# A change to a kernel

A Trainium2 kernel in Tile for eight cores. Each change is traced through the code before it is run; then its result is given, and at the end why.

## The inputs

From the reference program:

~~~python
kernel_name = 'mk_seq_postln_d1_jaxref_r4_c9b5e2'
~~~

The reference program's inputs, by name, type and shape, before any split over the cores:

~~~text
L0_attn_x: bfloat16 [8, 2048, 256]
L0_attn_Wq: bfloat16 [256, 256]
L0_attn_bq: bfloat16 [256]
L0_attn_Wk: bfloat16 [256, 256]
L0_attn_bk: bfloat16 [256]
L0_attn_Wv: bfloat16 [256, 256]
L0_attn_bv: bfloat16 [256]
L0_attn_Wo: bfloat16 [256, 256]
L0_attn_bo: bfloat16 [256]
L0_attn_rw: bfloat16 [16, 16, 64]
L0_ffn_Wg: bfloat16 [256, 1024]
L0_ffn_bg: bfloat16 [1024]
L0_ffn_Wu: bfloat16 [256, 1024]
L0_ffn_bu: bfloat16 [1024]
L0_ffn_Wd: bfloat16 [1024, 256]
L0_ffn_bd: bfloat16 [256]
L0_ffn_Wq: bfloat16 [256, 512]
L0_ffn_keys: bfloat16 [4, 64, 2, 64]
L0_ffn_down_embed: bfloat16 [1024, 256]
L0_ffn_up_embed: bfloat16 [1024, 256]
~~~

## The kernel

This version passes the check below. Lines that stand in the diff are not repeated here, as marked.

~~~python
import concourse.bass as bass
import concourse.tile as tile
from concourse import mybir
from concourse.masks import make_identity
F32 = mybir.dt.float32
BF16 = mybir.dt.bfloat16
I32 = mybir.dt.int32
ALU = mybir.AluOpType
ACTF = mybir.ActivationFunctionType
AX = mybir.AxisListType
def input_shard_spec():
    return {"L0_attn_x": (("core_a", "core_b", "hbm"), None, None)}
def kernel(tc: tile.TileContext, ins: dict, outs: list) -> None:
    nc = tc.nc
    out = outs[0][:]
    x_in = ins["L0_attn_x"][:]
    A = lambda n: ins["L0_attn_" + n][:]
    Fi = lambda n: ins["L0_ffn_" + n][:]
    V, S, P, T = nc.vector, nc.scalar, nc.gpsimd, nc.tensor
    EPS = 1e-6
    LNEPS = 1e-5
    from contextlib import ExitStack
    with ExitStack() as st:
# ... lines 24 to 29 stand in the diff
        pa3 = pa_st.enter_context(tc.sbuf_pool(name="pa3", bufs=3))
        ps_mm = psum("ps_mm", 3)
        ps_y = psum("ps_y", 2)
# ... lines 33 to 38 stand in the diff
        wk = cp.tile([128, 2, 256], BF16, name="wk")
        wv = cp.tile([128, 2, 256], BF16, name="wv")
        wq = cp.tile([128, 2, 256], BF16, name="wq")
        wo = cp.tile([128, 2, 256], BF16, name="wo")
        rwl = pa.tile([128, 2, 64], BF16, name="rwl")
        brow = cp.tile([128, 2, 256], BF16, name="brow")
# ... lines 45 to 51 stand in the diff
        keys = pa.tile([128, 2, 128], BF16, name="keys")
        ident = cp.tile([128, 128], BF16, name="ident")
        make_identity(nc, ident[:])
        bvb = pa.tile([128, 256], BF16, name="bvb")
        V.memset(brow[:], 0.0)
        w2 = lambda a: a.rearrange("(c p) e -> p c e", p=128)
        vec = lambda a: a.rearrange("(c p) -> c p", p=128)
        ld = nc.sync.dma_start
        ld2 = nc.scalar.dma_start
        ld(out=x_sb[:, 0:4, :], in_=xv[:, 0:4, :])
        ld2(out=wk[:], in_=w2(A("Wk")))
        ld(out=bcol_in[18:20, :], in_=vec(A("bk")))
        ld2(out=bcol_in[16:18, :], in_=vec(A("bq")))
        ld(out=x_sb[:, 4:8, :], in_=xv[:, 4:8, :])
        ld2(out=rwl[:], in_=A("rw").rearrange("(c h) e f -> (h e) c f", c=2))
        ld(out=wv[:], in_=w2(A("Wv")))
        ld2(out=bcol_in[0:8, :], in_=vec(Fi("bg")))
        ld2(out=bcol_in[8:16, :], in_=vec(Fi("bu")))
        ld(out=x_sb[:, 8:12, :], in_=xv[:, 8:12, :])
        ld(out=wq[:], in_=w2(A("Wq")))
        ld(out=x_sb[:, 12:16, :], in_=xv[:, 12:16, :])
        ld(out=bvb[:], in_=A("bv").partition_broadcast(128))
        ld(out=wo[:], in_=w2(A("Wo")))
        ld(out=brow[0:1, 0, :], in_=A("bo").unsqueeze(0))
        ld(out=brow[0:1, 1, :], in_=Fi("bd").unsqueeze(0))
        ld(out=keys[:], in_=w2(Fi("keys").rearrange("h k p n -> (h k) (p n)")))
        for dc in range(2):
            src = Fi("Wq")[dc * 128:(dc + 1) * 128, :].rearrange("d (p h n) -> d p h n", p=2, h=4)
            for pp in range(2):
                ld(out=wfq[:, dc, :, pp, :], in_=src[:, pp])
        ld(out=de[:], in_=w2(Fi("down_embed")))
        ld(out=wg[:], in_=w2(Fi("Wg")))
        ld(out=wu[:], in_=w2(Fi("Wu")))
        ld(out=wd[:], in_=w2(Fi("Wd")))
        ld(out=ue[:], in_=w2(Fi("up_embed")))
        hm_i = cp.tile([128, 8], I32, name="hm_i")
        P.iota(hm_i[:], [[-16, 8]], base=0, channel_multiplier=1)
        hm1 = cp.tile([128, 8], BF16, name="hm1")
        hm = cp.tile([128, 8], BF16, name="hm")
        V.tensor_scalar(out=hm1[:], in0=hm_i[:], scalar1=0.0, scalar2=None, op0=ALU.is_ge)
        V.scalar_tensor_tensor(out=hm[:], in0=hm_i[:], scalar=15.0, in1=hm1[:], op0=ALU.is_le, op1=ALU.mult)
        rwb = cp.tile([128, 2, 8, 64], BF16, name="rwb")
        for c in range(2):
            V.tensor_tensor(out=rwb[:, c], in0=rwl[:, c].unsqueeze(1).to_broadcast([128, 8, 64]),
                            in1=hm[:].unsqueeze(2).to_broadcast([128, 8, 64]), op=ALU.mult)
        rwf = rwb[:].rearrange("p c h f -> p c (h f)")
        ones0 = cp.tile([128, 128], BF16, name="ones0")
        P.memset(ones0[:], 0.0)
        P.memset(ones0[0:1, :], 1.0)
        epsc = cp.tile([128, 128], BF16, name="epsc")
        P.memset(epsc[:], EPS)
        kvm = cp.tile([128, 8, 34], BF16, name="kvm")
        P.memset(kvm[:], 0.0)
        P.memset(kvm[0:64, :, 0:16], 1.0)
        P.memset(kvm[0:64, :, 32:33], 1.0)
        P.memset(kvm[64:128, :, 16:32], 1.0)
        P.memset(kvm[64:128, :, 33:34], 1.0)
        kio = cp.tile([128, 512], I32, name="kio")
        P.iota(kio[:], [[0, 8], [1, 64]], base=0, channel_multiplier=0)
        iotaJ = cp.tile([128, 128, 2], BF16, name="iotaJ")
        P.iota(iotaJ[:], [[1, 128], [0, 2]], base=0, channel_multiplier=0, allow_small_or_imprecise_dtypes=True)
        mhalf = cp.tile([128, 4], F32, name="mhalf")
        P.memset(mhalf[:], -0.5)
        iota8 = cp.tile([128, 8, 32], BF16, name="iota8")
        P.iota(iota8[:], [[1, 8], [0, 32]], base=0, channel_multiplier=0, allow_small_or_imprecise_dtypes=True)
        tokm = cp.tile([128, 4, 32], BF16, name="tokm")
# ... lines 118 to 244 stand in the diff
            V.bn_aggr(out=mv[:], in_=bst[:])
            rs = p3.tile([128, 1], F32, name="rs")
            P.tensor_scalar(out=mv[:, 1:2], in0=mv[:, 1:2], scalar1=LNEPS, scalar2=None, op0=ALU.add)
# ... lines 248 to 443 stand in the diff
~~~

## The check

Each version is built for the chip and then run in the instruction-level simulator with its race detector on. The run must end, and the outputs must be finite and agree with the reference within bounds. A version can fail by a data race, a semaphore race, a deadlock, NaN or inf, wrong values, a read of memory that it has not written, or a refusal by the build. The simulator fills memory that was never written with NaN and refuses most reads of bytes that still belong to an earlier tile. Tile gives a tile its slot at its first write; tiles of one tag take their slots in the order in which the code first writes them, while other ready work may be reordered; a deadlock over slots is found when the kernel is built.

## Change 1, to the kernel above

~~~diff
--- before.py
+++ after.py
@@ -24,6 +24,7 @@
         pool = lambda name, bufs: st.enter_context(tc.sbuf_pool(name=name, bufs=bufs))
         psum = lambda name, bufs: st.enter_context(tc.psum_pool(name=name, bufs=bufs))
         cp = pool("const", 1)
+        p1 = pool("p1", 1)
         p2 = pool("p2", 2)
         pa_st = ExitStack()
         pa = pa_st.enter_context(tc.sbuf_pool(name="pa", bufs=1))
@@ -33,6 +34,7 @@
         ps_sm = psum("ps_sm", 2)
         ps_g = psum("ps_g", 1)
         MM = lambda: ps_mm.tile([128, 512], F32, name="mm", tag="mm")
+        SM = lambda shape, dt, name: ps_sm.tile(shape, dt, name=name, tag="sm")
         YY = lambda: ps_y.tile([128, 512], F32, name="yy", tag="yy")
         x_sb = pa.tile([128, 16, 256], BF16, name="x_sb")
         xv = x_in[0].rearrange("(p t) d -> p t d", t=16)
@@ -45,7 +47,7 @@
         bcol_in = pa.tile([32, 128], BF16, name="bcol_in")
         wg = cp.tile([128, 2, 1024], BF16, name="wg")
         wu = cp.tile([128, 2, 1024], BF16, name="wu")
-        de = pa.tile([128, 8, 256], BF16, name="de")
+        de = cp.tile([128, 8, 256], BF16, name="de")
         ue = cp.tile([128, 8, 256], BF16, name="ue")
         wd = cp.tile([128, 8, 256], BF16, name="wd")
         wfq = pa.tile([128, 2, 4, 2, 64], BF16, name="wfq")
@@ -118,127 +120,138 @@
         P.memset(tokm[:], 0.0)
         for q in range(4):
             P.memset(tokm[32 * q:32 * q + 32, q, :], 1.0)
-        bct = ps_sm.tile([128, 32], BF16, name="bct", tag="sm")
-        T.transpose(bct[:, 0:20], bcol_in[0:20, :], ident[0:20, 0:20])
-        bcol = cp.tile([128, 20], F32, name="bcol")
-        V.tensor_copy(out=bcol[:], in_=bct[:, 0:20])
         BG = lambda c: bcol[:, c:c + 1]
         BU = lambda c: bcol[:, 8 + c:9 + c]
         BQ = lambda m: bcol[:, 16 + m:17 + m]
         BK = lambda m: bcol[:, 18 + m:19 + m]
-        onec = cp.tile([128, 1], BF16, name="onec")
-        P.memset(onec[:], 1.0)
         xT = cp.tile([128, 2, 2048], BF16, name="xT")
         vext = pa.tile([128, 16, 8, 34], BF16, name="vext")
         P.memset(vext[:, :, :, 32:34], 1.0)
-        kvx = ps_g.tile([128, 276], F32, name="kvx", tag="g")
-        kv = kvx[:, 0:272].rearrange("p (a b) -> p a b", b=34)
-        xs = kvx[:, 272:274]
-        def make_q(b):
+        bcol = cp.tile([128, 20], F32, name="bcol")
+        kvm2 = cp.tile([128, 8, 32], BF16, name="kvm2")
+        kvx = ps_g.tile([128, 8, 34], F32, name="kvx", tag="g")
+        deT = cp.tile([128, 2, 1024], BF16, name="deT")
+        keyT = cp.tile([128, 2, 128], BF16, name="keyT")
+        wfqT = cp.tile([128, 4, 256], BF16, name="wfqT")
+        wsim = cp.tile([128, 2, 512], BF16, name="wsim")
+        kvb = cp.tile([128, 8, 34], BF16, name="kvb")
+        dp = st.enter_context(tc.tile_pool(name="land", bufs=1, space=bass.MemoryType.DRAM))
+        every = [dp.tile([8, 128, 1024], BF16, name="every%d" % b) for b in range(3)]
+        lastland = [cp.tile([128, 8, 256], BF16, name="ll%d" % t) for t in range(4)]
+        ET = mybir.EngineType
+        qTs, qps = {}, {}
+        def q_chunks(b):
             bs = slice(b * 512, b * 512 + 512)
-            qT = p2.tile([128, 2, 512], BF16, name="qT")
-            for m in range(2):
+            def qT_piece(m):
+                if m == 0:
+                    qTs[b] = p2.tile([128, 2, 512], BF16, name="qT")
+                    qps[b] = p2.tile([128, 8, 512], BF16, name="qp")
                 pp = MM()
                 for dc in range(2):
                     T.matmul(pp[:], wq[:, dc, m * 128:m * 128 + 128], xT[:, dc, bs], start=dc == 0, stop=dc == 1)
-                S.activation(out=qT[:, m, :], in_=pp[:], func=ACTF.Identity, bias=BQ(m), scale=1.0)
-            qp = p2.tile([128, 8, 512], BF16, name="qp")
-            for pr in range(8):
+                S.activation(out=qTs[b][:, m, :], in_=pp[:], func=ACTF.Identity, bias=BQ(m), scale=1.0)
+            def qp_piece(pr):
                 m, r = pr // 4, pr % 4
                 pp = MM()
-                T.matmul(pp[:], rwf[:, m, r * 128:r * 128 + 128], qT[:, m, :], start=True, stop=True)
-                if b == 0 and r % 2:
-                    V.tensor_scalar(out=qp[:, pr, :], in0=pp[:], scalar1=0.0, scalar2=None, op0=ALU.max)
-                else:
-                    S.activation(out=qp[:, pr, :], in_=pp[:], func=ACTF.Relu)
-            return qp
-        for b in range(4):
+                T.matmul(pp[:], rwf[:, m, r * 128:r * 128 + 128], qTs[b][:, m, :], start=True, stop=True)
+                S.activation(out=qps[b][:, pr, :], in_=pp[:], func=ACTF.Relu)
+            return [lambda m=m: qT_piece(m) for m in range(2)] + [lambda p=p: qp_piece(p) for p in range(8)]
+        def x_transpose(b):
             bs = slice(b * 512, b * 512 + 512)
-            tp = ps_sm.tile([128, 2, 512], BF16, name="tp", tag="sm")
+            tp = SM([128, 2, 512], BF16, "tp")
             for t in range(4):
                 for dc in range(2):
                     T.transpose(tp[:, dc, t * 128:t * 128 + 128], x_sb[:, 4 * b + t, dc * 128:dc * 128 + 128], ident[:])
-            V.tensor_copy(out=xT[:, :, bs], in_=tp[:])
-            kT = pa3.tile([128, 2, 512], BF16, name="kT")
+            S.copy(out=xT[:, :, bs], in_=tp[:])
+        kTs = {}
+        def k_proj(b, m):
+            bs = slice(b * 512, b * 512 + 512)
+            if m == 0:
+                kTs[b] = pa.tile([128, 2, 512], BF16, name="kT%d" % (b % 2))
+            pp = YY()
+            for dc in range(2):
+                T.matmul(pp[:], wk[:, dc, m * 128:m * 128 + 128], xT[:, dc, bs], start=dc == 0, stop=dc == 1)
+            S.activation(out=kTs[b][:, m, :], in_=pp[:], func=ACTF.Identity, bias=BK(m), scale=1.0)
+        def v_pair(tt0):
+            vp = YY()
+            for u in range(2):
+                for dc in range(2):
+                    T.matmul(vp[:, u * 256:u * 256 + 256], xT[:, dc, (tt0 + u) * 128:(tt0 + u) * 128 + 128], wv[:, dc, :],
+                             start=dc == 0, stop=dc == 1)
+            S.activation(out=vext[:, tt0:tt0 + 2, :, 0:32].rearrange("p t a b -> p (t a) b"),
+                         in_=vp[:].rearrange("p (a b) -> p a b", b=32), func=ACTF.Copy)
+        kpts = {}
+        def k_feat(tt):
+            b, t = tt // 4, tt % 4
+            kpts[tt] = pa3.tile([128, 2, 4, 128], BF16, name="kpt")
             for m in range(2):
-                kp_ = YY()
+                pp = MM()
+                T.matmul(pp[:], kTs[b][:, m, t * 128:t * 128 + 128], rwf[:, m, :], start=True, stop=True)
+                V.tensor_scalar(out=kpts[tt][:, m].rearrange("p r f -> p (r f)"), in0=pp[:], scalar1=0.0, scalar2=EPS,
+                                op0=ALU.max, op1=ALU.add)
+        def kv_acc(tt):
+            for pr in range(8):
+                T.matmul(kvx[:, pr, :], kpts[tt][:, pr // 4, pr % 4, :], vext[:, tt, pr, :],
+                         start=(tt == 0 and pr == 0), stop=tt == 15, skip_group_check=True)
+        with tc.manual_schedule(engines={ET.PE, ET.Activation, ET.DVE}):
+            x_transpose(0)
+            bct = SM([128, 32], BF16, "bct")
+            T.transpose(bct[:, 0:20], bcol_in[0:20, :], ident[0:20, 0:20])
+            V.tensor_copy(out=bcol[:], in_=bct[:, 0:20])
+            k_proj(0, 0)
+            k_proj(0, 1)
+            q0 = q_chunks(0)
+            for tt in range(16):
+                b = tt // 4
+                if tt % 2 == 0:
+                    v_pair(tt)
+                if b < 3:
+                    if tt % 4 == 1:
+                        x_transpose(b + 1)
+                    elif tt % 4 == 2:
+                        k_proj(b + 1, 0)
+                    elif tt % 4 == 3:
+                        k_proj(b + 1, 1)
+                else:
+                    for _ in range(2):
+                        q0.pop(0)()
+                k_feat(tt)
+                if tt >= 2:
+                    kv_acc(tt - 2)
+            V.tensor_tensor(out=kvm2[:], in0=bvb[:].rearrange("p (a b) -> p a b", b=32), in1=kvm[:, :, 0:32], op=ALU.mult)
+            kv_acc(14)
+            q0.pop(0)()
+            kv_acc(15)
+            q0.pop(0)()
+            t1 = pa.tile([128, 8, 32], F32, name="t1")
+            V.tensor_tensor(out=t1[:], in0=kvm2[:], in1=kvx[:, :, 32:33].to_broadcast([128, 8, 32]), op=ALU.mult)
+            kvf = pa.tile([128, 8, 34], F32, name="kvf")
+            V.tensor_tensor(out=kvf[:], in0=kvx[:], in1=kvm[:], op=ALU.mult)
+            V.tensor_tensor(out=kvb[:, :, 0:32], in0=kvf[:, :, 0:32], in1=t1[:], op=ALU.add)
+            V.tensor_copy(out=kvb[:, :, 32:34], in_=kvf[:, :, 32:34])
+            tp = SM([128, 2, 128], BF16, "tp3")
+            for c in range(2):
+                T.transpose(tp[:, c, :], keys[:, c, :], ident[:])
+            S.copy(out=keyT[:], in_=tp[:])
+            tp = SM([128, 4, 256], BF16, "tp4")
+            for h in range(4):
                 for dc in range(2):
-                    T.matmul(kp_[:], wk[:, dc, m * 128:m * 128 + 128], xT[:, dc, bs], start=dc == 0, stop=dc == 1)
-                S.activation(out=kT[:, m, :], in_=kp_[:], func=ACTF.Identity, bias=BK(m), scale=1.0)
-            for t2 in range(2):
-                vp = YY()
-                for u in range(2):
-                    tt = 4 * b + 2 * t2 + u
-                    for dc in range(2):
-                        T.matmul(vp[:, u * 256:u * 256 + 256], xT[:, dc, tt * 128:tt * 128 + 128], wv[:, dc, :],
-                                 start=dc == 0, stop=dc == 1)
-                tt0 = 4 * b + 2 * t2
-                S.activation(out=vext[:, tt0:tt0 + 2, :, 0:32].rearrange("p t a b -> p (t a) b"),
-                             in_=vp[:].rearrange("p (a b) -> p a b", b=32), func=ACTF.Copy)
-                for u in range(2):
-                    tt = tt0 + u
-                    kpt = pa3.tile([128, 2, 4, 128], BF16, name="kpt")
-                    for m in range(2):
-                        pp = MM()
-                        tk = (2 * t2 + u) * 128
-                        T.matmul(pp[:], kT[:, m, tk:tk + 128], rwf[:, m, :], start=True, stop=True)
-                        o = kpt[:, m].rearrange("p r f -> p (r f)")
-                        if m == 0 or tt % 8 == 0:
-                            V.tensor_scalar(out=o, in0=pp[:], scalar1=0.0, scalar2=None, op0=ALU.max)
-                        else:
-                            S.activation(out=o, in_=pp[:], func=ACTF.Relu)
-                    for pr in range(8):
-                        T.matmul(kv[:, pr, :], kpt[:, pr // 4, pr % 4, :], vext[:, tt, pr, :],
-                                 start=(tt == 0 and pr == 0), stop=False, skip_group_check=True)
-                    for dc in range(2):
-                        T.matmul(xs[:, dc:dc + 1], x_sb[:, tt, dc * 128:dc * 128 + 128], onec[:],
-                                 start=False, stop=(tt == 15), skip_group_check=True)
-        qp0 = make_q(0)
-        xse = pa.tile([128, 2, 128], BF16, name="xse")
-        V.tensor_scalar(out=xse[:], in0=xs.unsqueeze(2).to_broadcast([128, 2, 128]), scalar1=EPS, scalar2=None, op0=ALU.mult)
-        for dc in range(2):
-            T.matmul(kv[:, :, 0:32], xse[:, dc, :], wv[:, dc, :], start=False, stop=dc == 1, skip_group_check=True)
-        ksm = pa.tile([128, 8], F32, name="ksm")
-        V.tensor_scalar(out=ksm[:], in0=kv[:, :, 32], scalar1=EPS * 2048, scalar2=None, op0=ALU.add)
-        t1 = pa.tile([128, 8, 32], F32, name="t1")
-        V.tensor_tensor(out=t1[:], in0=bvb[:].rearrange("p (a b) -> p a b", b=32),
-                        in1=ksm[:].unsqueeze(2).to_broadcast([128, 8, 32]), op=ALU.mult)
-        kvf = pa.tile([128, 8, 34], F32, name="kvf")
-        V.tensor_tensor(out=kvf[:, :, 0:32], in0=kv[:, :, 0:32], in1=t1[:], op=ALU.add)
-        V.tensor_copy(out=kvf[:, :, 32:34], in_=ksm[:].unsqueeze(2).to_broadcast([128, 8, 2]))
-        kvb = cp.tile([128, 8, 34], BF16, name="kvb")
-        V.tensor_tensor(out=kvb[:], in0=kvf[:], in1=kvm[:], op=ALU.mult)
-        deT = cp.tile([128, 2, 1024], BF16, name="deT")
-        for dc in range(2):
-            tp = ps_sm.tile([128, 8, 128], BF16, name="tp2", tag="sm")
-            for c in range(8):
-                T.transpose(tp[:, c, :], de[:, c, dc * 128:dc * 128 + 128], ident[:])
-            V.tensor_copy(out=deT[:, dc, :], in_=tp[:].rearrange("p a b -> p (a b)"))
-        keyT = cp.tile([128, 2, 128], BF16, name="keyT")
-        tp = ps_sm.tile([128, 2, 128], BF16, name="tp3", tag="sm")
-        for c in range(2):
-            T.transpose(tp[:, c, :], keys[:, c, :], ident[:])
-        V.tensor_copy(out=keyT[:], in_=tp[:])
-        wfqT = pa.tile([128, 4, 256], BF16, name="wfqT")
-        tp = ps_sm.tile([128, 4, 256], BF16, name="tp4", tag="sm")
-        for h in range(4):
-            for dc in range(2):
-                T.transpose(tp[:, h, dc * 128:dc * 128 + 128], wfq[:, dc, h].rearrange("d p n -> d (p n)"), ident[:])
-        V.tensor_copy(out=wfqT[:], in_=tp[:])
-        wsim = cp.tile([128, 2, 512], BF16, name="wsim")
-        for dc in range(2):
-            for pp in range(2):
-                wp = MM()
-                for h in range(4):
-                    T.matmul(wp[:, h * 64:h * 64 + 64], wfqT[pp * 64:pp * 64 + 64, h, dc * 128:dc * 128 + 128],
-                             keyT[pp * 64:pp * 64 + 64, h // 2, (h % 2) * 64:(h % 2) * 64 + 64], start=True, stop=True)
-                S.copy(out=wsim[:, dc, pp * 256:pp * 256 + 256], in_=wp[:, 0:256])
-        dp = st.enter_context(tc.tile_pool(name="land", bufs=1, space=bass.MemoryType.DRAM))
-        every = [dp.tile([8, 128, 1024], BF16, name="every%d" % b) for b in range(3)]
-        lastland = [cp.tile([128, 8, 256], BF16, name="ll%d" % t) for t in range(4)]
+                    T.transpose(tp[:, h, dc * 128:dc * 128 + 128], wfq[:, dc, h].rearrange("d p n -> d (p n)"), ident[:])
+            S.copy(out=wfqT[:], in_=tp[:])
+        def wsim_part(dc, pp):
+            wp = MM()
+            for h in range(4):
+                T.matmul(wp[:, h * 64:h * 64 + 64], wfqT[pp * 64:pp * 64 + 64, h, dc * 128:dc * 128 + 128],
+                         keyT[pp * 64:pp * 64 + 64, h // 2, (h % 2) * 64:(h % 2) * 64 + 64], start=True, stop=True)
+            S.copy(out=wsim[:, dc, pp * 256:pp * 256 + 256], in_=wp[:, 0:256])
+        def deT_part(dc, half):
+            tp = ps_mm.tile([128, 4, 128], BF16, name="tp2", tag="mm")
+            for c in range(4):
+                T.transpose(tp[:, c, :], de[:, half * 4 + c, dc * 128:dc * 128 + 128], ident[:])
+            S.copy(out=deT[:, dc, half * 512:half * 512 + 512], in_=tp[:].rearrange("p a b -> p (a b)"))
         pa_st.close()
         p3 = st.enter_context(tc.sbuf_pool(name="p3", bufs=3, reuse_waits="tile"))
-        def ln_tile(yp, dst):
+        def ln_stats(yp):
             bst = p3.tile([128, 6], F32, name="bst")
             V.bn_stats(out=bst[:], in_=yp)
             mv = p3.tile([128, 2], F32, name="mv")
@@ -248,196 +261,286 @@
             P.tensor_tensor(out=rs[:], in0=mv[:, 1:2], in1=mhalf[:, 0:1], op=ALU.pow)
             nm = p3.tile([128, 1], F32, name="nm")
             P.tensor_scalar(out=nm[:], in0=mv[:, 0:1], scalar1=rs[:], scalar2=-1.0, op0=ALU.mult, op1=ALU.mult)
-            S.activation(out=dst, in_=yp, func=ACTF.Identity, scale=rs[:], bias=nm[:])
-        def stage1(b, qp):
-            ob = p2.tile([128, 4, 256], BF16, name="obf")
-            for t in range(4):
-                at = ps_sm.tile([128, 8, 34], F32, name="at", tag="sm")
-                T.matmul(at[:], epsc[:], kvb[:], start=True, stop=False, skip_group_check=True)
-                for pr in range(8):
-                    T.matmul(at[:, pr, :], qp[:, pr, t * 128:t * 128 + 128], kvb[:, pr, :], start=False, stop=pr == 7,
-                             skip_group_check=True)
-                nr = p3.tile([128, 8, 2], F32, name="nr")
-                V.tensor_scalar(out=nr[:], in0=at[:, :, 32:34], scalar1=EPS, scalar2=None, op0=ALU.add)
-                rn = p3.tile([128, 8, 2], F32, name="rn")
-                V.reciprocal(out=rn[:], in_=nr[:])
-                V.tensor_tensor(out=ob[:, t, :].rearrange("p (a h d) -> p a h d", a=8, h=2),
-                                in0=at[:, :, 0:32].rearrange("p a (h d) -> p a h d", h=2),
-                                in1=rn[:].unsqueeze(3).to_broadcast([128, 8, 2, 16]), op=ALU.mult)
-            oT = p2.tile([128, 2, 512], BF16, name="oT")
-            x1 = p2.tile([128, 4, 256], BF16, name="x1")
-            x1T = p2.tile([128, 2, 512], BF16, name="x1T")
-            for t in range(4):
-                ts = slice(t * 128, t * 128 + 128)
-                gs = slice(b * 512 + t * 128, b * 512 + t * 128 + 128)
-                tp = ps_sm.tile([128, 2, 128], BF16, name="tpo", tag="sm")
-                for dc in range(2):
-                    T.transpose(tp[:, dc, :], ob[:, t, dc * 128:dc * 128 + 128], ident[:])
-                S.copy(out=oT[:, :, ts], in_=tp[:])
-                yp = YY()
-                yp = yp[:, 0:256]
-                for dc in range(2):
-                    T.matmul(yp, oT[:, dc, ts], wo[:, dc, :], start=dc == 0, stop=False)
-                T.matmul(yp, ones0[:], brow[:, 0, :], start=False, stop=False)
-                for dc in range(2):
-                    T.matmul(yp[:, dc * 128:dc * 128 + 128], xT[:, dc, gs], ident[:], start=False, stop=dc == 1)
-                ln_tile(yp, x1[:, t, :])
-                tp = ps_sm.tile([128, 2, 128], BF16, name="tpo", tag="sm")
-                for dc in range(2):
-                    T.transpose(tp[:, dc, :], x1[:, t, dc * 128:dc * 128 + 128], ident[:])
-                S.copy(out=x1T[:, :, ts], in_=tp[:])
-            return x1T
-        def topk(b, x1T):
-            tv = p2.tile([128, 2, 16, 8], F32, name="tv")
-            for t in range(4):
-                sp = ps_sm.tile([128, 512], F32, name="sim", tag="sm")
-                for dc in range(2):
-                    T.matmul(sp[:], x1T[:, dc, t * 128:t * 128 + 128], wsim[:, dc, :], start=dc == 0, stop=dc == 1)
-                pk = p3.tile([128, 512], I32, name="pk")
-                V.scalar_tensor_tensor(out=pk[:], in0=sp[:].bitcast(I32), scalar=-64, in1=kio[:],
-                                       op0=ALU.bitwise_and, op1=ALU.bitwise_or)
-                pkf = pk[:].bitcast(F32)
-                for pp in range(2):
-                    for h in range(4):
-                        V.max(out=tv[:, pp, t * 4 + h, :], in_=pkf[:, (pp * 4 + h) * 64:(pp * 4 + h) * 64 + 64])
+            return rs, nm
+        class Blk:
+            pass
+        blk = [Blk() for _ in range(4)]
+        def A1(b, t):
+            B = blk[b]
+            if t == 0:
+                B.ob = p2.tile([128, 4, 256], BF16, name="obf")
+                B.oT = p2.tile([128, 2, 512], BF16, name="oT")
+                B.x1 = p2.tile([128, 4, 256], BF16, name="x1")
+                B.x1T = p2.tile([128, 2, 512], BF16, name="x1T")
+                B.tv = p2.tile([128, 2, 16, 8], F32, name="tv")
+                B.yp, B.ln = {}, {}
+            qp = qps[b]
+            at = SM([128, 8, 34], F32, "at")
+            T.matmul(at[:], epsc[:], kvb[:], start=True, stop=False, skip_group_check=True)
+            for pr in range(8):
+                T.matmul(at[:, pr, :], qp[:, pr, t * 128:t * 128 + 128], kvb[:, pr, :], start=False, stop=pr == 7,
+                         skip_group_check=True)
+            nr = p3.tile([128, 8, 2], F32, name="nr")
+            V.tensor_scalar(out=nr[:], in0=at[:, :, 32:34], scalar1=EPS, scalar2=None, op0=ALU.add)
+            rn = p3.tile([128, 8, 2], F32, name="rn")
+            V.reciprocal(out=rn[:], in_=nr[:])
+            V.tensor_tensor(out=B.ob[:, t, :].rearrange("p (a h d) -> p a h d", a=8, h=2),
+                            in0=at[:, :, 0:32].rearrange("p a (h d) -> p a h d", h=2),
+                            in1=rn[:].unsqueeze(3).to_broadcast([128, 8, 2, 16]), op=ALU.mult)
+        def A2(b, t):
+            B = blk[b]
+            tp = SM([128, 2, 128], BF16, "tpo")
+            for dc in range(2):
+                T.transpose(tp[:, dc, :], B.ob[:, t, dc * 128:dc * 128 + 128], ident[:])
+            S.copy(out=B.oT[:, :, t * 128:t * 128 + 128], in_=tp[:])
+        def A3(b, t):
+            B = blk[b]
+            gs = slice(b * 512 + t * 128, b * 512 + t * 128 + 128)
+            yp = YY()[:, 0:256]
+            T.matmul(yp, ones0[:], brow[:, 0, :], start=True, stop=False)
+            for dc in range(2):
+                T.matmul(yp[:, dc * 128:dc * 128 + 128], xT[:, dc, gs], ident[:], start=False, stop=False)
+            for dc in range(2):
+                T.matmul(yp, B.oT[:, dc, t * 128:t * 128 + 128], wo[:, dc, :], start=False, stop=dc == 1)
+            B.yp[t] = yp
+            B.ln[t] = ln_stats(yp)
+        def A3b(b, t):
+            B = blk[b]
+            rs, nm = B.ln[t]
+            S.activation(out=B.x1[:, t, :], in_=B.yp[t], func=ACTF.Identity, scale=rs[:], bias=nm[:])
+        def A4(b, t):
+            B = blk[b]
+            tp = SM([128, 2, 128], BF16, "tpo")
+            for dc in range(2):
+                T.transpose(tp[:, dc, :], B.x1[:, t, dc * 128:dc * 128 + 128], ident[:])
+            S.copy(out=B.x1T[:, :, t * 128:t * 128 + 128], in_=tp[:])
+        def A5(b, t):
+            B = blk[b]
+            sp = SM([128, 512], F32, "sim")
+            for dc in range(2):
+                T.matmul(sp[:], B.x1T[:, dc, t * 128:t * 128 + 128], wsim[:, dc, :], start=dc == 0, stop=dc == 1)
+            pk = p3.tile([128, 512], I32, name="pk")
+            V.scalar_tensor_tensor(out=pk[:], in0=sp[:].bitcast(I32), scalar=-64, in1=kio[:],
+                                   op0=ALU.bitwise_and, op1=ALU.bitwise_or)
+            pkf = pk[:].bitcast(F32)
+            for pp in range(2):
+                for h in range(4):
+                    V.max(out=B.tv[:, pp, t * 4 + h, :], in_=pkf[:, (pp * 4 + h) * 64:(pp * 4 + h) * 64 + 64])
+        def A_step(b, k, mid=None):
+            if 0 <= k - 3 < 4:
+                A3b(b, k - 3)
+            if 0 <= k < 4:
+                A1(b, k)
+            if 0 <= k - 1 < 4:
+                A2(b, k - 1)
+            if 0 <= k - 2 < 4:
+                A3(b, k - 2)
+            if mid is not None:
+                mid()
+            if 0 <= k - 3 < 4:
+                A4(b, k - 3)
+            if 0 <= k - 4 < 4:
+                A5(b, k - 4)
+        SEGS = [(0, 1, 8, 0), (1, 2, 4, 8), (2, 4, 2, 12), (4, 8, 1, 16)]
+        def K1(b):
+            B = blk[b]
+            tv = B.tv
             ti = p2.tile([128, 2, 16, 8], I32, name="ti")
             V.tensor_scalar(out=ti[:], in0=tv[:].bitcast(I32), scalar1=63, scalar2=None, op0=ALU.bitwise_and)
-            cv = p2.tile([128, 16, 20], F32, name="cv")
-            ci = p2.tile([128, 16, 20], F32, name="ci")
-            cj = p2.tile([128, 16, 20], I32, name="cj")
-            segs = [(0, 1, 8, 0), (1, 2, 4, 8), (2, 4, 2, 12), (4, 8, 1, 16)]
-            for (a0, a1, nb, off) in segs:
+            B.cv = p2.tile([128, 16, 20], F32, name="cv")
+            for (a0, a1, nb, off) in SEGS:
                 na = a1 - a0
                 shp = [128, 16, na, nb]
-                o4 = lambda tl: tl[:, :, off:off + na * nb].rearrange("p g (a b) -> p g a b", a=na)
-                xa = lambda tl: tl[:, 0, :, a0:a1].unsqueeze(3).to_broadcast(shp)
-                yb = lambda tl: tl[:, 1, :, 0:nb].unsqueeze(2).to_broadcast(shp)
-                V.tensor_tensor(out=o4(cv), in0=xa(tv), in1=yb(tv), op=ALU.add)
+                V.tensor_tensor(out=B.cv[:, :, off:off + na * nb].rearrange("p g (a b) -> p g a b", a=na),
+                                in0=tv[:, 0, :, a0:a1].unsqueeze(3).to_broadcast(shp),
+                                in1=tv[:, 1, :, 0:nb].unsqueeze(2).to_broadcast(shp), op=ALU.add)
+            ci = p2.tile([128, 16, 20], F32, name="ci")
             tx = p2.tile([128, 16, 8], F32, name="tx")
             P.tensor_scalar(out=tx[:], in0=ti[:, 0], scalar1=64.0, scalar2=None, op0=ALU.mult)
             ty = p2.tile([128, 16, 8], F32, name="ty")
             P.tensor_copy(out=ty[:], in_=ti[:, 1])
-            for (a0, a1, nb, off) in segs:
+            for (a0, a1, nb, off) in SEGS:
                 na = a1 - a0
                 shp = [128, 16, na, nb]
                 P.tensor_tensor(out=ci[:, :, off:off + na * nb].rearrange("p g (a b) -> p g a b", a=na),
                                 in0=tx[:, :, a0:a1].unsqueeze(3).to_broadcast(shp),
                                 in1=ty[:, :, 0:nb].unsqueeze(2).to_broadcast(shp), op=ALU.add)
-            P.tensor_scalar(out=cj[:], in0=ci[:], scalar1=1023.0, scalar2=None, op0=ALU.min)
+            B.cj = p2.tile([128, 16, 20], I32, name="cj")
+            P.tensor_scalar(out=B.cj[:], in0=ci[:], scalar1=1023.0, scalar2=None, op0=ALU.min)
+        def K2(b):
+            B = blk[b]
             cpk = p2.tile([128, 16, 20], I32, name="cpk")
-            V.scalar_tensor_tensor(out=cpk[:], in0=cv[:].bitcast(I32), scalar=-1024, in1=cj[:],
+            V.scalar_tensor_tensor(out=cpk[:], in0=B.cv[:].bitcast(I32), scalar=-1024, in1=B.cj[:],
                                    op0=ALU.bitwise_and, op1=ALU.bitwise_or)
-            sel = p2.tile([128, 16, 8], F32, name="sel")
+            B.sel = p2.tile([128, 16, 8], F32, name="sel")
             for g in range(16):
-                V.max(out=sel[:, g, :], in_=cpk[:, g, :].bitcast(F32))
+                V.max(out=B.sel[:, g, :], in_=cpk[:, g, :].bitcast(F32))
             df = p2.tile([128, 16, 8], F32, name="df")
-            V.tensor_tensor(out=df[:], in0=sel[:], in1=sel[:, :, 0:1].to_broadcast([128, 16, 8]), op=ALU.subtract)
-            ex = p2.tile([128, 16, 8], F32, name="ex")
-            S.activation(out=ex[:], in_=df[:], func=ACTF.Exp)
-            sm = p2.tile([128, 16], F32, name="smx")
-            V.tensor_reduce(out=sm[:], in_=ex[:], axis=AX.X, op=ALU.add)
-            rc = p2.tile([128, 16], F32, name="rc")
-            V.reciprocal(out=rc[:], in_=sm[:])
-            pb = p2.tile([128, 16, 8], BF16, name="pb")
-            V.tensor_tensor(out=pb[:], in0=ex[:], in1=rc[:].unsqueeze(2).to_broadcast([128, 16, 8]), op=ALU.mult)
+            V.tensor_tensor(out=df[:], in0=B.sel[:], in1=B.sel[:, :, 0:1].to_broadcast([128, 16, 8]), op=ALU.subtract)
+            B.ex = p2.tile([128, 16, 8], F32, name="ex")
+            S.activation(out=B.ex[:], in_=df[:], func=ACTF.Exp)
+        def K3(b):
+            B = blk[b]
+            si = B.sel[:].rearrange("p a b -> p (a b)").bitcast(I32)
             li = p2.tile([128, 128], I32, name="li")
-            V.tensor_scalar(out=li[:], in0=sel[:].rearrange("p a b -> p (a b)").bitcast(I32), scalar1=127, scalar2=None,
-                            op0=ALU.bitwise_and)
+            V.tensor_scalar(out=li[:], in0=si, scalar1=127, scalar2=None, op0=ALU.bitwise_and)
             hi = p2.tile([128, 128], I32, name="hi")
-            V.tensor_scalar(out=hi[:], in0=sel[:].rearrange("p a b -> p (a b)").bitcast(I32), scalar1=7, scalar2=7,
-                            op0=ALU.logical_shift_right, op1=ALU.bitwise_and)
+            V.tensor_scalar(out=hi[:], in0=si, scalar1=7, scalar2=7, op0=ALU.logical_shift_right, op1=ALU.bitwise_and)
             lb = p2.tile([128, 128], BF16, name="lb")
             V.tensor_copy(out=lb[:], in_=li[:])
             hb = p2.tile([128, 128], BF16, name="hb")
             V.tensor_copy(out=hb[:], in_=hi[:])
-            lT = p2.tile([128, 4, 32], BF16, name="lT")
+            B.lT = p2.tile([128, 4, 32], BF16, name="lT")
             hT = p2.tile([128, 4, 32], BF16, name="hT")
+            V.transpose(B.lT[:].rearrange("p a b -> p (a b)"), lb[:])
+            V.transpose(hT[:].rearrange("p a b -> p (a b)"), hb[:])
+            sm = p2.tile([128, 16], F32, name="smx")
+            V.tensor_reduce(out=sm[:], in_=B.ex[:], axis=AX.X, op=ALU.add)
+            rc = p2.tile([128, 16], F32, name="rc")
+            V.reciprocal(out=rc[:], in_=sm[:])
+            pb = p2.tile([128, 16, 8], BF16, name="pb")
+            V.tensor_tensor(out=pb[:], in0=B.ex[:], in1=rc[:].unsqueeze(2).to_broadcast([128, 16, 8]), op=ALU.mult)
             pT = p2.tile([128, 4, 32], BF16, name="pT")
-            V.transpose(lT[:].rearrange("p a b -> p (a b)"), lb[:])
-            V.transpose(hT[:].rearrange("p a b -> p (a b)"), hb[:])
             V.transpose(pT[:].rearrange("p a b -> p (a b)"), pb[:].rearrange("p a b -> p (a b)"))
-            X = p2.tile([128, 4, 8, 32], BF16, name="X")
-            V.tensor_tensor(out=X[:], in0=hT[:].unsqueeze(2).to_broadcast([128, 4, 8, 32]),
+            B.X = p2.tile([128, 4, 8, 32], BF16, name="X")
+            V.tensor_tensor(out=B.X[:], in0=hT[:].unsqueeze(2).to_broadcast([128, 4, 8, 32]),
                             in1=iota8[:].unsqueeze(1).to_broadcast([128, 4, 8, 32]), op=ALU.is_equal)
-            pm = p2.tile([128, 4, 4, 32], BF16, name="pm")
-            P.tensor_tensor(out=pm[:], in0=pT[:].unsqueeze(2).to_broadcast([128, 4, 4, 32]),
+            B.pm = p2.tile([128, 4, 4, 32], BF16, name="pm")
+            P.tensor_tensor(out=B.pm[:], in0=pT[:].unsqueeze(2).to_broadcast([128, 4, 4, 32]),
                             in1=tokm[:].unsqueeze(1).to_broadcast([128, 4, 4, 32]), op=ALU.mult)
-            return lT, X, pm
-        def onehots(t, lT, X, pm):
+            B.Y, B.XP = {}, {}
+        def onehot(b, t):
+            B = blk[b]
             Y = p3.tile([128, 16, 128, 2], BF16, name="Y")
-            lv = lT[:, t, :].rearrange("p (a b) -> p a b", b=2).unsqueeze(2)
+            lv = B.lT[:, t, :].rearrange("p (a b) -> p a b", b=2).unsqueeze(2)
             for hh in range(2):
                 hs = slice(8 * hh, 8 * hh + 8)
                 V.tensor_tensor(out=Y[:, hs], in0=lv[:, hs].to_broadcast([128, 8, 128, 2]),
                                 in1=iotaJ[:].unsqueeze(1).to_broadcast([128, 8, 128, 2]), op=ALU.is_equal)
             XP = p3.tile([128, 8, 4, 32], BF16, name="XP")
-            V.tensor_tensor(out=XP[:], in0=X[:, t].unsqueeze(2).to_broadcast([128, 8, 4, 32]),
-                            in1=pm[:, t].unsqueeze(1).to_broadcast([128, 8, 4, 32]), op=ALU.mult)
-            return Y, XP
-        def stage3(b, x1T, ids):
-            hid = p2.tile([128, 8, 512], BF16, name="hid")
-            Sz = p2.tile([128, 8, 512], BF16, name="Sz")
+            V.tensor_tensor(out=XP[:], in0=B.X[:, t].unsqueeze(2).to_broadcast([128, 8, 4, 32]),
+                            in1=B.pm[:, t].unsqueeze(1).to_broadcast([128, 8, 4, 32]), op=ALU.mult)
+            B.Y[t], B.XP[t] = Y, XP
+        def guz(b, c):
+            B = blk[b]
+            if c == 0:
+                B.hid = p1.tile([128, 8, 512], BF16, name="hid")
+                B.Sz = p2.tile([128, 8, 512], BF16, name="Sz")
+                B.ot = p2.tile([128, 4, 256], BF16, name="ot")
+                B.y2, B.ln2, B.Pt = {}, {}, {}
+            cs_ = slice(c * 128, c * 128 + 128)
+            x1T = B.x1T
+            gp = MM()
+            for dc in range(2):
+                T.matmul(gp[:], wg[:, dc, cs_], x1T[:, dc, :], start=dc == 0, stop=dc == 1)
+            sg = p3.tile([128, 512], BF16, name="sg")
+            S.activation(out=sg[:], in_=gp[:], func=ACTF.Silu, bias=BG(c), scale=1.0)
+            up = MM()
+            for dc in range(2):
+                T.matmul(up[:], wu[:, dc, cs_], x1T[:, dc, :], start=dc == 0, stop=dc == 1)
+            us = p3.tile([128, 512], BF16, name="us")
+            S.activation(out=us[:], in_=up[:], func=ACTF.Identity, bias=BU(c), scale=1.0)
+            P.tensor_tensor(out=B.hid[:, c, :], in0=us[:], in1=sg[:], op=ALU.mult)
+            zp = MM()
+            for dc in range(2):
+                T.matmul(zp[:], deT[:, dc, cs_], x1T[:, dc, :], start=dc == 0, stop=dc == 1)
+            S.activation(out=B.Sz[:, c, :], in_=zp[:], func=ACTF.Silu)
+        def Ghalf(b, t, hh):
+            B = blk[b]
+            if hh == 0:
+                B.Pt[t] = p2.tile([128, 8, 4, 2, 16], BF16, name="Pt")
+            G = ps_g.tile([128, 8, 4, 16], F32, name="G", tag="g")
+            for s in range(16):
+                g = hh * 16 + s
+                T.matmul(G[:, :, :, s], B.Y[t][:, g // 2, :, g % 2], B.XP[t][:, :, :, g], start=True, stop=True)
+            Szv = B.Sz[:].rearrange("p c (t q h s) -> p c t q h s", t=4, q=4, h=2)
+            V.tensor_tensor(out=B.Pt[t][:, :, :, hh, :], in0=G[:], in1=Szv[:, :, t, :, hh, :], op=ALU.mult)
+        def y2_mlp(b, t):
+            B = blk[b]
+            ts = slice(t * 128, t * 128 + 128)
+            yp = YY()[:, 0:256]
+            T.matmul(yp, ones0[:], brow[:, 1, :], start=True, stop=False)
+            for dc in range(2):
+                T.matmul(yp[:, dc * 128:dc * 128 + 128], B.x1T[:, dc, ts], ident[:], start=False, stop=False)
             for c in range(8):
-                cs_ = slice(c * 128, c * 128 + 128)
-                gp = MM()
-                for dc in range(2):
-                    T.matmul(gp[:], wg[:, dc, cs_], x1T[:, dc, :], start=dc == 0, stop=dc == 1)
-                sg = p3.tile([128, 512], BF16, name="sg")
-                S.activation(out=sg[:], in_=gp[:], func=ACTF.Silu, bias=BG(c), scale=1.0)
-                up = MM()
-                for dc in range(2):
-                    T.matmul(up[:], wu[:, dc, cs_], x1T[:, dc, :], start=dc == 0, stop=dc == 1)
-                us = p3.tile([128, 512], BF16, name="us")
-                S.activation(out=us[:], in_=up[:], func=ACTF.Identity, bias=BU(c), scale=1.0)
-                P.tensor_tensor(out=hid[:, c, :], in0=us[:], in1=sg[:], op=ALU.mult)
-                zp = MM()
-                for dc in range(2):
-                    T.matmul(zp[:], deT[:, dc, cs_], x1T[:, dc, :], start=dc == 0, stop=dc == 1)
-                S.activation(out=Sz[:, c, :], in_=zp[:], func=ACTF.Silu)
-            Szv = Sz[:].rearrange("p c (t q h s) -> p c t q h s", t=4, q=4, h=2)
-            ot = p2.tile([128, 4, 256], BF16, name="ot")
+                T.matmul(yp, B.hid[:, c, ts], wd[:, c, :], start=False, stop=False)
+            B.y2[t] = yp
+        def y2_exp(b, t):
+            B = blk[b]
+            yp = B.y2[t]
+            for c in range(8):
+                T.matmul(yp, B.Pt[t][:, c].rearrange("p q h s -> p (q h s)"), ue[:, c, :], start=False, stop=c == 7)
+            B.ln2[t] = ln_stats(yp)
+        def ln2_apply(b, t):
+            B = blk[b]
+            rs, nm = B.ln2[t]
+            S.activation(out=B.ot[:, t, :], in_=B.y2[t], func=ACTF.Identity, scale=rs[:], bias=nm[:])
+        grp = [list(range(8))]
+        def send(b):
+            B = blk[b]
+            with tc.collective(replica_groups=grp, shared_outs=[every[b][:]], sems=1) as cc:
+                (recv,) = cc.sems
+                inc = cc.remote_dma_broadcast_einops(every[b][:], B.ot[:].rearrange("p t d -> p (t d)"), remote_sem=recv,
+                                                     repeat="R p f -> S R p f")
+                cc.wait_inc(recv, inc, acquire=[every[b][:]])
+            ld(out=out.rearrange("r (p t) d -> r p t d", t=16)[:, :, 4 * b:4 * b + 4, :].rearrange("r p t d -> r p (t d)"),
+               in_=every[b][:])
+        def run(f):
+            if f is not None:
+                f()
+        with tc.manual_schedule(engines={ET.PE, ET.Activation, ET.DVE, ET.Pool}):
+            q1 = q_chunks(1)
+            prep = [lambda: wsim_part(0, 0), lambda: wsim_part(0, 1), lambda: wsim_part(1, 0), lambda: wsim_part(1, 1),
+                    lambda: deT_part(0, 0), lambda: deT_part(1, 0), lambda: deT_part(0, 1), lambda: deT_part(1, 1)]
+            for k in range(8):
+                def mid(k=k):
+                    prep[k]()
+                    q1.pop(0)()
+                    if k >= 6:
+                        q1.pop(0)()
+                A_step(0, k, mid)
+            for b in range(4):
+                for k in range(8):
+                    def mid(k=k):
+                        guz(b, k)
+                        if b == 0:
+                            run({0: lambda: K1(0), 1: lambda: K2(0), 2: lambda: K3(0)}.get(k))
+                            run({4: lambda: onehot(0, 0), 5: lambda: onehot(0, 1), 7: lambda: onehot(0, 2)}.get(k))
+                        else:
+                            run({1: lambda: onehot(b, 0), 3: lambda: onehot(b, 1), 5: lambda: onehot(b, 2)}.get(k))
+                    if b < 3:
+                        A_step(b + 1, k, mid)
+                    else:
+                        mid()
+                    if b > 0 and k == 1:
+                        send(b - 1)
+                qn = q_chunks(b + 2) if b < 2 else []
+                if b == 3:
+                    lastcc = tc.collective(replica_groups=grp, shared_outs=[l[:] for l in lastland], sems=4)
+                    cc = lastcc.__enter__()
+                for t in range(4):
+                    Ghalf(b, t, 0)
+                    y2_mlp(b, t)
+                    if t == 0:
+                        onehot(b, 3)
+                    Ghalf(b, t, 1)
+                    for _ in range(3):
+                        if qn:
+                            qn.pop(0)()
+                    if t > 0:
+                        ln2_apply(b, t - 1)
+                        if b == 3:
+                            inc = cc.remote_dma_broadcast_einops(lastland[t - 1][:], blk[b].ot[:, t - 1, :],
+                                                                 remote_sem=cc.sems[t - 1], repeat="R p f -> S p R f")
+                            cc.wait_inc(cc.sems[t - 1], inc, acquire=[lastland[t - 1][:]])
+                    y2_exp(b, t)
+                    if b < 3:
+                        run({0: lambda: K1(b + 1), 1: lambda: K2(b + 1), 2: lambda: K3(b + 1)}.get(t))
+                ln2_apply(b, 3)
+                if b == 3:
+                    inc = cc.remote_dma_broadcast_einops(lastland[3][:], blk[b].ot[:, 3, :],
+                                                         remote_sem=cc.sems[3], repeat="R p f -> S p R f")
+                    cc.wait_inc(cc.sems[3], inc, acquire=[lastland[3][:]])
+                    lastcc.__exit__(None, None, None)
             for t in range(4):
-                Y, XP = onehots(t, *ids)
-                Pt = p2.tile([128, 8, 4, 2, 16], BF16, name="Pt")
-                for hh in range(2):
-                    G = ps_g.tile([128, 8, 4, 16], F32, name="G", tag="g")
-                    for s in range(16):
-                        g = hh * 16 + s
-                        T.matmul(G[:, :, :, s], Y[:, g // 2, :, g % 2], XP[:, :, :, g], start=True, stop=True)
-                    V.tensor_tensor(out=Pt[:, :, :, hh, :], in0=G[:], in1=Szv[:, :, t, :, hh, :], op=ALU.mult)
-                ts = slice(t * 128, t * 128 + 128)
-                yp = YY()
-                yp = yp[:, 0:256]
-                for c in range(8):
-                    T.matmul(yp, hid[:, c, ts], wd[:, c, :], start=c == 0, stop=False)
-                T.matmul(yp, ones0[:], brow[:, 1, :], start=False, stop=False)
-                for dc in range(2):
-                    T.matmul(yp[:, dc * 128:dc * 128 + 128], x1T[:, dc, ts], ident[:], start=False, stop=False)
-                for c in range(8):
-                    T.matmul(yp, Pt[:, c].rearrange("p q h s -> p (q h s)"), ue[:, c, :], start=False, stop=c == 7)
-                ln_tile(yp, ot[:, t, :])
-            grp = [list(range(8))]
-            if b < 3:
-                with tc.collective(replica_groups=grp, shared_outs=[every[b][:]], sems=1) as cc:
-                    (recv,) = cc.sems
-                    inc = cc.remote_dma_broadcast_einops(every[b][:], ot[:].rearrange("p t d -> p (t d)"), remote_sem=recv,
-                                                         repeat="R p f -> S R p f")
-                    cc.wait_inc(recv, inc, acquire=[every[b][:]])
-                ld(out=out.rearrange("r (p t) d -> r p t d", t=16)[:, :, 4 * b:4 * b + 4, :].rearrange("r p t d -> r p (t d)"),
-                   in_=every[b][:])
-            else:
-                with tc.collective(replica_groups=grp, shared_outs=[l[:] for l in lastland], sems=4) as cc:
-                    for t in range(4):
-                        inc = cc.remote_dma_broadcast_einops(lastland[t][:], ot[:, t, :], remote_sem=cc.sems[t],
-                                                             repeat="R p f -> S p R f")
-                        cc.wait_inc(cc.sems[t], inc, acquire=[lastland[t][:]])
-                for t in range(4):
-                    ld(out=out.rearrange("r (p t) d -> p r t d", t=16)[:, :, 4 * b + t, :], in_=lastland[t][:])
-        prev = None
-        for b in range(4):
-            x1T = stage1(b, qp0 if b == 0 else make_q(b))
-            yx = topk(b, x1T)
-            if prev is not None:
-                stage3(*prev)
-            prev = (b, x1T, yx)
-        stage3(*prev)
+                ld(out=out.rearrange("r (p t) d -> p r t d", t=16)[:, :, 12 + t, :], in_=lastland[t][:])
~~~

### Trace

1. The diff in order.
 - Hunk 1 adds pool `p1` (bufs 1).
 - Hunk 2 adds `SM` on tag "sm" (2 banks).
 - Hunk 3 moves `de` from `pa` to `cp`.
 - Hunk 4 rewrites the K/V phase under a manual order for PE, ACT and DVE. EPS moves into `kpt`; `xs`, `onec` and `ksm` go; `kvm2` comes; `wfqT` moves to `cp`.
 - Hunk 5 splits the attention, top-k and FFN into pieces under a manual order that includes Pool. `hid` moves to `p1`, and the last collective stays open over the last tail loop.

2. Space, in bytes per partition, tiles rounded up to 32.
 - `cp`: 5,120 for the four 1,024 weights and `brow`, 20,480 for `wg, wu, de, ue, wd`, 256 `ident`, 96 `hm*`, 2,048 `rwb`, 512 `ones0`/`epsc`, 544 `kvm`, 2,048 `kio`, 512 `iotaJ`, 32 `mhalf`, 512 `iota8`, 256 `tokm`, 8,192 `xT`, 96 `bcol`, 512 `kvm2`, 4,096 `deT`, 512 `keyT`, 2,048 `wfqT`, 2,048 `wsim`, 544 `kvb`, 16,384 `ll`. Total 66,848.
 - `p1`: 8,192.
 - `p2`: 46,208 per set, twice 92,416.
 - `p3`: 14,592 per set, three times 43,776.
 - Sum 211,232. The Trainium skill's SBUF page leaves about 208 KiB, 212,992. The old form had `hid` twice in `p2` and lacked 6,656 of `cp` while holding `onec` at 32, which gives 212,800. The new total is 1,568 smaller.
 - `pa` plus `pa3` come to about 32.8 KB, below the `p3` that takes their place. Space closes.

3. PSUM: mm 3, yy 2, sm 2, g 1 make 8 banks. `tp2` is [128,4,128] bf16, 1 KiB in an mm slot. `tp` and `tp4` are 2 KiB, one bank each.

4. K/V order. At tt=0: `v_pair(0)`, `k_feat(0)`. At tt=1: `x_transpose(1)`. At tt=2: `v_pair(2)`, `k_proj(1,0)`, `kv_acc(0)`. At tt=3: `k_proj(1,1)`. At tt=4, `v_pair(4)` reads xT block 1, written at tt=1, and `k_feat(4)` reads both halves of kT1.
 - kT0 is rewritten for b=2 at tt=6; its readers were tt=0..3.
 - `kpt` has 3 slots: `k_feat(3)` reuses kpt(0), whose reader `kv_acc(0)` was emitted at tt=2. At tt=15 the slot is kpt(12), read by `kv_acc(12)` at tt=14.
 - `q0` has 10 pieces: 8 popped at tt=12..15, then 2. `bcol` is written before `k_proj(0,0)`. No slot is claimed ahead of its old reader.

5. Does `kvx` accumulate properly? Only `tt == 0 and pr == 0` has `start`. The Trainium skill's PSUM page says that clears the bits of the whole bank in the written quadrants, so pr 1..7 overwrite first and add afterwards. Nothing else starts a group in that bank before `kvf` reads it.

6. Is the arithmetic the same? Old: relu sums, plus EPS times the V sums through `xse`, plus `EPS * 2048` in `ksm`. New: `op0=ALU.max, op1=ALU.add` with EPS puts 1e-6 on each feature; columns 32:34 of `vext` are ones, so the key sum includes it. In bf16 the EPS vanishes beside larger features, an error far below bf16 rounding. `t1 = kvm2*ksum` with `kvm2 = bv*kvm`, and `kvf = kvx*kvm`, so `kvb` is the old (kv + bv·ksum)·mask. Each of these DVE operations has one PSUM input, and `kvb` columns 0:32 and 32:34 are both written. Values agree.

7. Moved reads after `pa_st.close()`. `wsim_part` reads `wfqT` and `keyT`, both `cp`; `deT_part` reads `de`, now `cp`; `q_chunks` reads `rwf` over `rwb`, `cp`. None touches `pa`.

8. First part of the second schedule. `prep` k=0..3 fills all four quarters of `wsim`; the first reader, `A5(0,0)`, comes at k=4 after `mid`. `deT` parts at k=4..7 cover both dc and both halves before `guz(0,0)`. `q1` pops 6+4=10. `A_step(b,k)` runs A3b(k-3), A1(k), A2(k-1), A3(k-2), mid, A4(k-3), A5(k-4). yp(t) is read at the following step before the next yp is written, so one yy bank is live. Every sm tile is consumed in its own function.

9. `qp` and `qT` have two slots. Block 2 is first written in the tail of b=0, after `A1(1,3)`, and takes block 0's slot, whose `A1(0,·)` readers are past. Block 3 takes block 1's. Three pops over four trips empty ten pieces.

10. Tail loop, yy tag: `y2_mlp(b,1)` opens the second bank while y2(0) still waits for `ln2_apply(b,0)`, emitted just after. Two live, two slots. At t=2, y2(0) has been read. After t=3, `ln2_apply(b,3)` ends the last. Groups are opened by `ones0` with start over all 256 columns, closed by the `ue` product; no other start falls in that bank.

11. Tag Y has 3 slots. `onehot` 0, 1, 2 come in the k loop, and at t=0 `onehot(b,3)` stands before `Ghalf(b,0,1)`, which still reads Y[0] and XP[0]. Can DVE hang? DVE stops at the write of Y[3] until PE finishes the second half's matmuls. PE's order is Ghalf(0,0), `y2_mlp(b,0)`, Ghalf(0,1). The last needs G's single bank, freed by the DVE product of Ghalf(0,0), which precedes `onehot(b,3)` on DVE. `y2_mlp` needs `hid` from Pool and a yy bank, both supplied by earlier work. So PE advances, Y[0] is freed, DVE goes on, and no cycle exists between the engines. It stalls but ends, provided the builder keeps order per engine and not across engines.

12. Other buffers. `hid` has one slot; `guz(b+1,0)` follows `y2_mlp(b,3)`. `Pt` is live only inside one t. `ot` of b is read by `send(b)` at k=1 of b+1; the slot returns at b+2. `x1T(b+1)` replaces x1T(b-1), last read by `y2_mlp(b-1,3)`. `tv` is complete at k=7, before K1. Widths 8+4+4+4=20 fill `cv` and `ci`. `X` and `pm` of b are last read by `onehot(b,3)` at t=0, before K3(b+1) at t=2.

13. Collectives. `send` carries the same broadcast and wait on its own semaphore. In the last one each `cc.sems[t]` gets one broadcast and one wait as before, each core sends before it waits, and the last `ln2_apply(b, 3)` precedes `lastland[3]`. The loads come after the exit. How `tc.collective` acts when it stays open across other work is not printed.

14. Legality: Pool operands are all SBUF; ACT and DVE read bf16 PSUM from the transposes at aligned addresses; DVE inputs start at partition 0.

15. Weighing: nothing found fails with certainty. The riskiest access is Y[3] over Y[0]; it is closed by G's release standing earlier on DVE than `onehot(b, 3)`. What remains is a build-time deadlock there or at the open collective. The forecast is a pass.

Verdict before the run: it passes the check (chance of passing: 80 in 100).

### Result

The version passed the check.

## Why change 1 passed

A near version was refused by the build:

~~~text
ValueError: Not enough space for pool "p3" with 42.75 kb per partition, max_allocated=0 in MemoryType.SB. There was 36.3125 kb per partition left
Pool allocated at kernel.py:285
~~~

From that version to this one:

~~~diff
--- before.py
+++ after.py
@@ -25,4 +25,5 @@
         psum = lambda name, bufs: st.enter_context(tc.psum_pool(name=name, bufs=bufs))
         cp = pool("const", 1)
+        p1 = pool("p1", 1)
         p2 = pool("p2", 2)
         pa_st = ExitStack()
@@ -424,5 +425,5 @@
             B = blk[b]
             if c == 0:
-                B.hid = p2.tile([128, 8, 512], BF16, name="hid")
+                B.hid = p1.tile([128, 8, 512], BF16, name="hid")
                 B.Sz = p2.tile([128, 8, 512], BF16, name="Sz")
                 B.ot = p2.tile([128, 4, 256], BF16, name="ot")
~~~

The change could most easily have broken on SBUF space. It moves `de` and `wfqT` to `cp` and adds `kvm2`, which is 4,096 + 2,048 + 512 = 6,656 more bytes per partition that stay allocated, while the 32 bytes of `onec` go. `B.hid = p1.tile([128, 8, 512], BF16, name="hid")` pays for this: one 8,192-byte slot where `p2` would keep two.

The near version differs only there. Its message says `p3` needed 42.75 KiB (43,776 bytes) and 36.3125 KiB (37,184) were left, so it was 6,592 short. With one slot fewer, 45,376 are left and `p3` fits with 1,600 to spare. The rule, from the message, is that a pool must fit whole in what is left when it is opened.

One slot is enough because `guz(b+1, 0)`, the next write of `hid`, comes after `y2_mlp(b, 3)`, its last reader, and Tile orders the reuse.

The other risk was `onehot(b, 3)` taking the slot of `Y[0]` while `Ghalf(b, 0, 1)` still reads it. The DVE product that frees `G` stands earlier on DVE, so PE can finish. The build and the simulator accepted this order; a chip run is not run.

The trace in hindsight. Step 2 decided it. Its sizes recount to 211,232, and its 43,776 for `p3` is exactly the message's 42.75 KiB. One sentence of step 6 is false as written: only the products that write `t1` and `kvf` have a PSUM input, while `kvm2`, both writes of `kvb` and their inputs are all in SBUF, so "at most one" was meant and the verdict is not touched. Its margin is wide: against "212,992" 1,760 bytes seem spare, but the message leaves 1,600. If the printed tiles are all there are, the room is 212,832, and the earlier kernel's 212,800 fitted by 32.

Step 12 closes the slot reuse of `hid` that the saving depends on; step 11 treats the separate reuse of `Y[0]`. Step 13 left open a collective held across other work. `cc.wait_inc` by default executes nothing and makes this core's later reads and writes of the `acquire=` buffers wait, so it does not itself hold PE and DVE. The pass settles that doubt and the deadlock doubt of step 11 for the build and simulator only.

To carry over. When a change moves tiles from a pool that is closed into one that stays open, add up every pool open at once in bytes. Where a buffer count is cut to pay for it, check that the last reader of the old contents precedes the next first write.
